# A change to a kernel

A Trainium2 kernel in raw Bass. Each change is traced through the code before it is run; then its result is given, and at the end why.

## The inputs

From the reference program:

~~~python
kernel_name = 'mk_conv_attn_hybrid_d2_conv_nchw256_r2_dcbaa4'
~~~

The reference program's inputs, by name, type and shape:

~~~text
x: float32 [4, 128, 32, 32]
L0_conv_Wq: float32 [16, 128]
L0_conv_bq: float32 [16]
L0_conv_Wk: float32 [16, 128]
L0_conv_bk: float32 [16]
L0_conv_Wv: float32 [128, 128]
L0_conv_bv: float32 [128]
L0_conv_gamma: float32 [1]
L1_attn_qkv_w: float32 [128, 2048]
L1_attn_qkv_b: float32 [2048]
L1_attn_lunchbox: float32 [128, 32]
L1_attn_proj_w: float32 [1024, 128]
L1_attn_proj_b: float32 [128]
L1_ffn_router_w: float32 [8, 128]
L1_ffn_w1: float32 [8, 341, 128]
L1_ffn_w2: float32 [8, 128, 341]
L1_ffn_w3: float32 [8, 341, 128]
~~~

## The kernel

This version passes the check below. Parts that the changes do not touch are left out, as marked.

~~~python
from contextlib import ExitStack
import concourse.bass as bass
from concourse import mybir
ALU = mybir.AluOpType
ACT = mybir.ActivationFunctionType
AX_X = mybir.AxisListType.X
F32 = mybir.dt.float32
F32R = mybir.dt.float32r
BF16 = mybir.dt.bfloat16
I32 = mybir.dt.int32
P = 128
C_IDENT = 0
C_LOW = 128
C_RANK = 129
C_BASE = 137
C_TILE = 145
FFN_MAX = 72
C_ROW = C_TILE + FFN_MAX
C_DIGIT = C_ROW + 1
C_IOTA = C_DIGIT + FFN_MAX
C_HIGH = C_IOTA + P
C_COLS = C_HIGH + 16
class Uses:
    def __init__(self, filled, drained, total, **first):
        self.filled, self.drained, self.total, self.first = filled, drained, total, first
    def before(self, i, use, n=0):
        return i * self.total + (self.first[use] + n + 1)
    def after(self, i, use, n=0):
        return i * self.total + (self.first[use] + n + 2)
    def full(self, i, use, n=0):
        return i * self.total + (self.first[use] + n + 1)
def conv_attn_moe_kernel(nc, x, cst, tri, tokid, pad_ids, wqk, bqk, wvT, bvB, gammaB, wq, bq, lunch, wvD, bvD, wp, bpB,
                         routerT, w13, w2T, out):
    IMAGES, C, N = x.shape
    TILES = N // P
    TOKENS = IMAGES * N
    DQK = 16
    STACK = 4 * DQK
    HEADS = wp.shape[1]
    EXPERTS = routerT.shape[1]
    HID2 = w13.shape[2]
    HID = HID2 // 2
    CHUNK = -(-HID // 3)
    REGION = TOKENS
    FFN_TILES = 2 * TOKENS // P + EXPERTS
    assert FFN_TILES == FFN_MAX
    RESULTS = 2 * TOKENS + 2 * EXPERTS * P
    HALVES = 2 * IMAGES
    SLOTS8 = 8
    GROUPS = FFN_TILES // SLOTS8
    assert GROUPS % 2 == 1
    AHEAD = 6
    H13 = 170
    W_A = HID2 // 2 + 1
    SLOTS = pad_ids.shape[0] * pad_ids.shape[1]
    HALF = N // 2
    VCOLS = C + 1
    RING = 4
    SCATTERS_FIRST = 12
    PAIRS = HEADS // 2
    ids_dram = nc.dram_tensor("ids_dram", [SLOTS, 1], I32, kind="Internal").ap()
    ln2_dram = nc.dram_tensor("ln2_dram", [TOKENS, C], F32, kind="Internal").ap()
    y_dram = nc.dram_tensor("y_dram", [RESULTS, C], F32, kind="Internal").ap()
    with ExitStack() as ctx:
        def sb(name, shape, dt=F32):
            return ctx.enter_context(nc.sbuf_tensor(name + "_sb", shape, dt))
        def psum(name, shape):
            return ctx.enter_context(nc.psum_tensor(name, shape, F32))
        def sem(name):
            return ctx.enter_context(nc.semaphore(name))
# ... lines 71 to 117 left out
        def by_stride(half, h):
            return half[:].rearrange("c (k p) -> c p k", k=HEADS)[:, h * (P // 2):(h + 1) * (P // 2), :]
# ... lines 120 to 133 left out
        prob = sb("prob", [P, TILES, EXPERTS])
        tie = sb("tie", [P, TILES, EXPERTS])
        others = sb("others", [P, TILES, EXPERTS])
        lesser = sb("lesser", [P, TILES])
        second = sb("second", [P, TILES])
        pick = sb("pick", [P, 2, TILES, EXPERTS])
        both = sb("both", [P, TILES, EXPERTS], BF16)
        gates = sb("gates", [P, 2, IMAGES * TILES])
        base = sb("base", [P, EXPERTS])
        tok = sb("tok", [P, IMAGES - 1, 2 * TILES], I32)
        slots = sb("slots", [P, IMAGES - 1, 2 * TILES], I32)
        counts_before = sb("counts_before", [P, EXPERTS])
        counts = sb("counts", [P, EXPERTS])
        packed = sb("packed", [P, EXPERTS])
        last_place = sb("last_place", [P, 2, 2 * TILES])
        last_int = sb("last_int", [P, 2, 2 * TILES], I32)
        ids_f = sb("ids_f", [P, FFN_TILES])
        counts_i = sb("counts_i", [P, EXPERTS], I32)
        n_tiles = sb("n_tiles", [P, EXPERTS])
        some_ends, more_ends, ends = (sb(name, [P, EXPERTS]) for name in ("some_ends", "more_ends", "ends"))
        past = sb("past", [1, FFN_TILES, EXPERTS])
        ended = sb("ended", [P, EXPERTS])
        tile_at = sb("tile_at", [P, 3])
        tile_row = sb("tile_row", [P, 1], I32)
        expert_f = sb("expert_f", [1, FFN_TILES])
        word_f = sb("word_f", [1, GROUPS])
        words = sb("words", [1, 1 + GROUPS], I32)
        table = sb("table", [1, GROUPS], I32)
        ids_rows = sb("ids_rows", [FFN_TILES, P], I32)
        ids_rows_f = sb("ids_rows_f", [FFN_TILES, P])
        ids = sb("ids", [P, FFN_TILES], I32)
        id_slot = sb("id_slot", [P, SLOTS8], I32)
        tok_slot = sb("tok_slot", [P, SLOTS8], I32)
        x_hi = [sb(f"x_hi{b}", [P, P], F32R) for b in range(2)]
        x_lo = [sb(f"x_lo{b}", [P, P], F32R) for b in range(2)]
        w2_s = [wq_s[0:CHUNK, :].rearrange("p (e c) -> p e c", c=C), wvD_s[0:CHUNK], xc[0:CHUNK, :].rearrange("p (e c) -> p e c", c=C)]
        spare, used = probs[:].rearrange("p m n -> p (m n)"), [0]
        def place(cols):
            used[0] += cols
            assert used[0] <= TILES * N
            return spare[:, used[0] - cols:used[0]]
        w13_raw = spare[:, 0:W13]
        of_place = xt[:].rearrange("p n c -> p (n c)").bitcast(BF16).rearrange("p (s q) -> p s q", q=P)
        of_tile = spare[:, W13:W13 + TILES * 3 * FFN_TILES].bitcast(BF16).rearrange("p (s k t) -> p s k t", k=3, t=FFN_TILES)
        x_rows = [place(C) for _ in range(SLOTS8)]
        y_rows = [place(C) for _ in range(SLOTS8)]
        silu1 = [place(HID) for _ in range(2)]
        hidden = [place(3 * CHUNK) for _ in range(2)]
        hiddenT = [place(3 * P).rearrange("p (k n) -> p k n", n=P) for _ in range(2)]
        y_in = probs[:].rearrange("p m n -> p (m n)").rearrange("p (h k n c) -> p h k n c", k=2, n=4, c=C)
        y_out = [place_of[:, 4 * h:4 * h + 4, :].rearrange("p n c -> p (n c)") for place_of in (t1, ln1, ln2, xt) for h in range(2)]
        bank_a = [psum(f"bank_a{h}", [P, 512]) for h in range(2)]
        bank_s = [psum(f"bank_s{h}", [P, N]) for h in range(2)]
        bank_c = [psum(f"bank_c{h}", [P, 512]) for h in range(2)]
        loaded = {n: sem(f"{n}_loaded") for n in ("cst", "wqk", "wv", "attn", "router", "w2", "tok")}
        x_loaded, w13_loaded, w13_parts = sem("x_loaded"), sem("w13_loaded"), sem("w13_parts")
        ids_cleared = sem("ids_cleared")
        consts_made, pool_made = sem("consts_made"), sem("pool_made")
        K = TILES // 2
        A = [Uses(sem("a_filled0"), sem("a_drained0"), 7 + TILES, qk=0, xt=1, v=2, scores=3, rows=3 + TILES, turned=4 + TILES, ln2=5 + TILES, route=6 + TILES),
             Uses(sem("a_filled1"), sem("a_drained1"), 6 + TILES, qk=0, xt=1, v=2, scores=3, rows=3 + TILES, turned=4 + TILES, ln2=5 + TILES)]
        S = [Uses(sem("s_filled0"), sem("s_drained0"), K + 1 + HEADS // 2, scores=0, rank=K, vh=K + 1),
             Uses(sem("s_filled1"), sem("s_drained1"), K + HEADS // 2, scores=0, vh=K)]
        Cb = [Uses(sem("c_filled0"), sem("c_drained0"), K + 3, pv=0, ln1=K, qsum=K + 1, attn=K + 2),
              Uses(sem("c_filled1"), sem("c_drained1"), K + 3, pv=0, ln1=K, bias=K + 1, attn=K + 2)]
        def routed(bank, i, use):
            past = isinstance(i, int) and i == IMAGES - 1
            first = bank.first["turned" if "turned" in bank.first else "rank"]
            return i + 1, use, -first if past else 0
        stack_step, max_step = sem("stack_step"), sem("max_step")
        norm_step, gate_step = sem("norm_step"), sem("gate_step")
        rstd_ready, exp_ready = sem("rstd_ready"), sem("exp_ready")
        ln2_stored, ids_stored = sem("ln2_stored"), sem("ids_stored")
        STACK_STEPS, MAX_STEPS, NORM_STEPS, GATE_STEPS = 2, 4, 16, 23
        LN1_STEP, SECOND_STEP, BOTH_STEP, SLOT_STEP = 8, 6, 11, 15
        LN2_STEP = (12, 16)
        setup, den_ready, tok_step = sem("setup"), sem("den_ready"), sem("tok_step")
        heads_made, vh_high, lnT_high, lnT_low = sem("heads_made"), sem("vh_high"), sem("lnT_high"), sem("lnT_low")
        wv_turned, wv_high, g_step, bias_ready = sem("wv_turned"), sem("wv_high"), sem("g_step"), sem("bias_ready")
        G_STEPS = 3
        MAX_BESIDE = [[], [], [0], [1], [2], [3], [4, 5], [6, 7]]
        table_ready, table_step = sem("table_ready"), sem("table_step")
        rows_ready, ids_loaded, ids_exact, ids_turned = sem("rows_ready"), sem("ids_loaded"), sem("ids_exact"), sem("ids_turned")
        w13_low = sem("w13_low")
        ids_ready, placed = sem("ids_ready"), sem("placed")
        slot_ready = sem("slot_ready")
        gathered = [sem(f"gathered{k}") for k in range(SLOTS8)]
        scattered = [sem(f"scattered{k}") for k in range(SLOTS8)]
        x_turned, x_hi_ready, x_lo_ready = sem("x_turned"), sem("x_hi_ready"), sem("x_lo_ready")
        h13_ready, silu_ready, hidden_ready = sem("h13_ready"), sem("silu_ready"), sem("hidden_ready")
        hidden_turned, hiddenT_ready = sem("hidden_turned"), sem("hiddenT_ready")
        y_ready, y_kept = sem("y_ready"), sem("y_kept")
        y_loaded = [sem(f"y_loaded{h}") for h in range(HALVES)]
        y_added, y_scaled, y_turned = sem("y_added"), sem("y_scaled"), sem("y_turned")
        out_kept, out_stored = sem("out_kept"), sem("out_stored")
        def experts_loop(eng, tile, begin=lambda group, groups: None):
            def body(first, groups):
                for j in range(groups * SLOTS8):
                    tile(first + j, j % SLOTS8, j)
            begin(0, 1)
            body(0, 1)
            for g in range((GROUPS - 3) // 2):
                begin(g * 2 + 1, 2)
                body(g * (2 * SLOTS8) + SLOTS8, 2)
            begin(GROUPS - 2, 2)
            body((GROUPS - 2) * SLOTS8, 2)
        def at_least(eng, s, value):
            if not isinstance(value, int) or value > 0:
                eng.wait_ge(s, value)
        def gathered_value(t, k):
            return (t - k) * (16 // SLOTS8) + 16
        scattered_value = gathered_value
        ident = cst_s[:, C_IDENT:C_IDENT + P]
        block = ctx.enter_context(nc.Block())
        @block.sync
        def _(sp):
            sp.dma_start(xc[:], x[0]).then_inc(x_loaded, 16)
            sp.dma_start(wqk_s[:], wqk).then_inc(loaded["wqk"], 16)
            sp.dma_start(vec_s[:, 0:1], bqk).then_inc(loaded["wqk"], 16)
            sp.dma_start(vec_s[:, 1:2], gammaB).then_inc(loaded["wqk"], 16)
            sp.dma_start(cst_s[:], cst).then_inc(loaded["cst"], 16)
            sp.dma_start(tri_s[:], tri).then_inc(loaded["cst"], 16)
            sp.dma_start(wvT_s[:], wvT).then_inc(loaded["wv"], 16)
            sp.dma_start(bvB_s[:], bvB).then_inc(loaded["wv"], 16)
            for dst, src in ((wq_s, wq), (bq_s, bq), (lunch_s, lunch), (wvD_s, wvD), (bvD_s, bvD), (wp_raw, wp), (bpB_s, bpB)):
                sp.dma_start(dst if dst is wp_raw else dst[:], src).then_inc(loaded["attn"], 16)
            sp.dma_start(routerT_s[:], routerT).then_inc(loaded["router"], 16)
            sp.dma_start(tok[:, 0, :], tokid).then_inc(loaded["tok"], 16)
            sp.dma_start(ids_dram.rearrange("(a b) c -> a (b c)", b=pad_ids.shape[1]), pad_ids).then_inc(ids_cleared, 16)
            def store_ln2(i):
                sp.wait_ge(norm_step, i * NORM_STEPS + NORM_STEPS)
                sp.dma_start(ln2_dram[bass.ds(i * N, N), :].rearrange("(n p) c -> p n c", p=P), ln2[:]).then_inc(ln2_stored, 16)
            def load_x(i):
                sp.wait_ge(A[1].filled, A[1].full(i - 1, "v"))
                sp.dma_start(xc[:], x[bass.ds(i, 1)].rearrange("i c n -> c (i n)")).then_inc(x_loaded, 16)
            load_x(1)
            for i in range(IMAGES - 2):
                store_ln2(i)
                load_x(i + 2)
            store_ln2(IMAGES - 2)
            for c in Cb:
                sp.wait_ge(c.filled, c.full(IMAGES - 1, "pv", K - 1))
            sp.dma_start(w13_raw, w13.rearrange("p e h -> p (e h)")).then_inc(w13_loaded, 16)
            for c in Cb:
                sp.wait_ge(c.filled, c.full(IMAGES - 1, "attn"))
            for k in range(3):
                sp.dma_start(w2_s[k], w2T[:, k]).then_inc(loaded["w2"], 16)
            store_ln2(IMAGES - 1)
            sp.wait_ge(ln2_stored, 16 * IMAGES + 16)
            for k in range(SLOTS8):
                sp.wait_ge(scattered[k], 16 * GROUPS)
            for h in range(HALVES):
                for k in range(2):
                    rows = y_dram[k * TOKENS + h * HALF:k * TOKENS + (h + 1) * HALF, :]
                    sp.dma_start(y_in[:, h, k], rows.rearrange("(n p) c -> p n c", p=P)).then_inc(y_loaded[h], 16)
            for h in range(HALVES):
                sp.wait_ge(out_kept, h + 1)
                sp.dma_start(out[h // 2, :, h % 2 * HALF:(h % 2 + 1) * HALF], y_out[h]).then_inc(out_stored, 16)
            sp.wait_ge(out_stored, 16 * HALVES)
        @block.tensor
        def _(pe):
            def mm(bank, lhsT, rhs, start=True, stop=True):
                return nc.tensor.matmul(bank, lhsT, rhs, start=start, stop=stop)
            def project_qk(i):
                pe.wait_ge(x_loaded, i * 16 + 16)
                for h in range(2):
                    pe.wait_ge(A[h].drained, A[h].before(i, "qk"))
                    mm(bank_a[h][:, :], wqk_s[:], xc[:, h * HALF:(h + 1) * HALF]).then_inc(A[h].filled, 1)
# ... lines 302 to 308 left out
            def project_v(i):
                for h in range(2):
                    pe.wait_ge(A[h].drained, A[h].before(i, "v"))
                    for j in range(4):
                        n = 4 * h + j
                        last = mm(bank_a[h][:, j * C:(j + 1) * C], xc[:, n * P:(n + 1) * P], wvT_s[:])
                    last.then_inc(A[h].filled, 1)
            def scores_by_query(i, n):
                if n == 0:
                    pe.wait_ge(stack_step, i * STACK_STEPS + (STACK_STEPS + 1))
                for h in range(2):
                    pe.wait_ge(A[h].drained, A[h].before(i, "scores", n))
                    mm(bank_a[h][:, :], q_stack[0:STACK, n * P:(n + 1) * P],
                       k_stack[0:STACK, h * HALF:(h + 1) * HALF]).then_inc(A[h].filled, 1)
            def max_rows(i):
                pe.wait_ge(max_step, i * MAX_STEPS + MAX_STEPS)
                for h in range(2):
                    pe.wait_ge(A[h].drained, A[h].before(i, "rows"))
                    for j in range(4):
                        last = nc.tensor.transpose(bank_a[h][0:STACK + 2, j * P:(j + 1) * P], max_cols[:, 4 * h + j, :], ident)
                    last.then_inc(A[h].filled, 1)
            def scores_by_key(i, m):
                if m == 0:
                    for h in range(2):
                        pe.wait_ge(A[h].drained, A[h].after(i, "rows"))
                s = S[m % 2]
                pe.wait_ge(s.drained, s.before(i, "scores", m // 2))
                for h in range(2):
                    last = mm(bank_s[m % 2][:, h * HALF:(h + 1) * HALF], k_stack[:, m * P:(m + 1) * P],
                              q_stack[:, h * HALF:(h + 1) * HALF])
                last.then_inc(s.filled, 1)
# ... lines 340 to 349 left out
            def turn_half(bank, src, h):
                for j in range(4):
                    last = nc.tensor.transpose(bank[:, j * C:(j + 1) * C], src[:, 4 * h + j, :], ident)
                return last
            def turn_ln1(i, h):
                pe.wait_ge(norm_step, i * NORM_STEPS + LN1_STEP // 2 * (h + 1))
                pe.wait_ge(Cb[h].drained, Cb[h].before(i, "ln1"))
                turn_half(bank_c[h], ln1, h).then_inc(Cb[h].filled, 1)
# ... lines 358 to 364 left out
            def head_sums(i):
                for h in range(2):
                    pe.wait_ge(Cb[h].drained, Cb[h].after(i, "ln1"))
                for hd in range(HEADS):
                    last = mm(bank_c[0][:, 2 * hd:2 * hd + 2], wq_s[:, hd * P:(hd + 1) * P], ln1_sum[:, :])
                last.then_inc(Cb[0].filled, 1)
            def head_values(i, hd):
                s = S[hd % 2]
                pe.wait_ge(s.drained, s.before(i, "vh", hd // 2))
                if hd == 0:
                    pe.wait_ge(lnT_high, 2 * i + 2)
                for n, (w, t) in enumerate(((wv_hi, lnT_hi), (wv_lo, lnT_hi), (wv_hi, lnT_lo))):
                    if hd == 0 and n == 2:
                        pe.wait_ge(lnT_low, 2 * i + 2)
                    for h in range(2):
                        last = mm(bank_s[hd % 2][:, h * HALF:(h + 1) * HALF], w[:, hd * C:(hd + 1) * C], t[:, h * HALF:(h + 1) * HALF],
                                  start=(n == 0), stop=(n == 2))
                last.then_inc(s.filled, 1)
            def biases(i):
                pe.wait_ge(g_step, i * G_STEPS + G_STEPS)
                pe.wait_ge(Cb[1].drained, Cb[1].before(i, "bias"))
                mm(bank_c[1][:, 0:HEADS], wp_sum[:], g_bv[:]).then_inc(Cb[1].filled, 1)
            def project_heads(i, pair, ks):
                h, r = pair // 2, pair % 2
                if ks.start == 0:
                    for s in S:
                        pe.wait_ge(s.drained, s.after(i, "vh", pair))
                    if r == 0:
                        pe.wait_ge(Cb[h].drained, Cb[h].before(i, "attn"))
                dst = bank_c[h][:, r * 2 * P:(r + 1) * 2 * P]
                for k in ks:
                    for n, (w, v) in enumerate(((wp_hi, vh_hi), (wp_lo, vh_hi), (wp_hi, vh_lo))):
                        last = mm(dst, w[:, k, :], v[:, 2 * r:2 * r + 2, k * P:(k + 1) * P],
                                  start=(k == 0 and n == 0), stop=(k == HEADS - 1 and n == 2))
                if r == 1 and ks.stop == HEADS:
                    last.then_inc(Cb[h].filled, 1)
            def turn_out(i, h):
                pe.wait_ge(Cb[h].drained, Cb[h].after(i, "attn"))
                pe.wait_ge(A[h].drained, A[h].before(*routed(A[h], i, "turned")))
                for j in range(4):
                    n = 4 * h + j
                    last = nc.tensor.transpose(bank_a[h][:, j * C:(j + 1) * C], outT[:, n * P:(n + 1) * P], ident)
                last.then_inc(A[h].filled, 1)
            def turn_ln2(i, h):
                pe.wait_ge(norm_step, i * NORM_STEPS + LN2_STEP[h])
                pe.wait_ge(A[h].drained, A[h].before(*routed(A[h], i, "ln2")))
                turn_half(bank_a[h], ln2, h).then_inc(A[h].filled, 1)
            def route(i, h):
                if h == 0:
                    pe.wait_ge(A[0].drained, A[0].before(*routed(A[0], i, "route")))
                pe.wait_ge(A[h].drained, A[h].after(*routed(A[h], i, "ln2")))
                for n in range(4 * h, 4 * h + 4):
                    last = mm(bank_a[0][:, n * EXPERTS:(n + 1) * EXPERTS], lnT[:, n * P:(n + 1) * P], routerT_s[:])
                if h == 1:
                    last.then_inc(A[0].filled, 1)
            def rank(i):
                pe.wait_ge(gate_step, i * GATE_STEPS + BOTH_STEP)
                pe.wait_ge(S[0].drained, S[0].before(*routed(S[0], i, "rank")))
                W = TILES * EXPERTS
                flat = both[:].rearrange("p n e -> p (n e)")
                mm(bank_s[0][:, 0:W], tri_s[:, 0:P], flat, stop=False)
                for n in range(1, TILES):
                    mm(bank_s[0][:, n * EXPERTS:W], tri_s[:, P:2 * P], flat[:, 0:W - n * EXPERTS], start=False, stop=False)
                for n in range(TILES):
                    last = mm(bank_s[0][:, W:W + EXPERTS], tri_s[:, P:2 * P], both[:, n, :], start=False, stop=(n == TILES - 1))
                last.then_inc(S[0].filled, 1)
            def pass_routing():
                for bank, uses in ((A[0], 3), (A[1], 2), (S[0], 1)):
                    pe.wait_ge(bank.drained, bank.before(0, "rank" if bank is S[0] else "turned"))
                    pe.sem_inc(bank.filled, uses)
                    pe.sem_inc(bank.drained, uses)
            def image(i, first=False, last=False):
                for n in range(TILES):
                    weigh_values(i, n)
                    if first and n == 0:
                        pass_routing()
                    if not first and n == 0:
                        turn_out(i - 1, 1)
                    if not first and n == 3:
                        for h in range(2):
                            turn_ln2(i - 1, h)
                    if not first and n == 4:
                        for h in range(2):
                            route(i - 1, h)
                if not last:
                    project_qk(i + 1)
                    project_xt(i + 1)
                turn_ln1(i, 0)
                if not first:
                    rank(i - 1)
                turn_ln1(i, 1)
                if not last:
                    project_v(i + 1)
                head_values(i, 0)
                head_sums(i)
                head_values(i, 1)
                for hd in range(2, HEADS):
                    if not last:
                        for n in MAX_BESIDE[hd]:
                            scores_by_query(i + 1, n)
                    head_values(i, hd)
                    if hd == 2:
                        biases(i)
                    if hd == 3:
                        project_heads(i, 0, range(HEADS))
                    if hd == 5:
                        project_heads(i, 1, range(HEADS))
                if not last:
                    max_rows(i + 1)
                turn_out(i, 0)
                for k in range(HEADS):
                    project_heads(i, 2 + k // 4, range(k % 4 * 2, k % 4 * 2 + 2))
                    if not last:
                        scores_by_key(i + 1, k)
                if last:
                    turn_out(i, 1)
            pe.wait_ge(loaded["wqk"], 48)
            project_qk(0)
            pe.wait_ge(loaded["cst"], 32)
            project_xt(0)
            pe.wait_ge(loaded["wv"], 32)
            project_v(0)
            pe.wait_ge(consts_made, 4)
            for n in range(TILES):
                scores_by_query(0, n)
            turn_wv()
            max_rows(0)
            pe.wait_ge(wv_high, 3)
            for m in range(TILES):
                scores_by_key(0, m)
            pe.wait_ge(loaded["router"], 16)
            pe.wait_ge(heads_made, 7)
            image(0, first=True)
            for i in range(1, IMAGES - 1):
                image(i)
            image(IMAGES - 1, last=True)
            for h in range(2):
                turn_ln2(IMAGES - 1, h)
                route(IMAGES - 1, h)
            rank(IMAGES - 1)
            def turn_x(t, k):
                at_least(pe, x_lo_ready, t - 1)
                pe.wait_ge(gathered[k], gathered_value(t, k))
                nc.tensor.transpose(bank_a[k % 2][:, 0:P], x_rows[k], ident).then_inc(x_turned, 1)
            def hidden13(t, k, e):
                pe.wait_ge(x_lo_ready, t + 1)
                at_least(pe, hidden_ready, t - 1)
                hi, lo = x_hi[k % 2], x_lo[k % 2]
                for h, cols in enumerate((slice(0, W_A), slice(W_A, HID2))):
                    dst = bank_s[k % 2][:, H13 + cols.start:H13 + cols.stop]
                    for n, (x_part, w_part) in enumerate(((hi, w13_hi), (hi, w13_lo), (lo, w13_hi))):
                        last = mm(dst, x_part[:], w_part.rearrange("p (e h) -> p e h", h=HID2)[:, bass.ds(e, 1), cols].rearrange("p a h -> p (a h)"), start=(n == 0), stop=(n == 2))
                last.then_inc(h13_ready, 1)
            def turn_hidden(t, k):
                pe.wait_ge(hidden_ready, t + 1)
                at_least(pe, hiddenT_ready, t)
                for c in range(3):
                    last = nc.tensor.transpose(bank_c[0][0:CHUNK, c * P:(c + 1) * P], hidden[k % 2][:, c * CHUNK:(c + 1) * CHUNK], ident)
                last.then_inc(hidden_turned, 1)
            def result(t, k, e):
                pe.wait_ge(hiddenT_ready, t + 1)
                at_least(pe, y_kept, t)
                for c in range(3):
                    rows = min(CHUNK, HID - c * CHUNK)
                    last = mm(bank_c[1][:, 0:C], hiddenT[k % 2][0:rows, c, :],
                              w2_s[c][0:rows, bass.ds(e, 1), :].rearrange("p a c -> p (a c)"), start=(c == 0), stop=(c == 2))
                last.then_inc(y_ready, 1)
            def tile(t, k, j):
                hidden13(t, k, experts[j + 2])
                if not isinstance(t, int) or t + 2 < FFN_TILES:
                    turn_x(t + 2, (k + 2) % SLOTS8)
                if not isinstance(t, int) or t >= 1:
                    turn_hidden(t - 1, (k - 1) % SLOTS8)
                if not isinstance(t, int) or t >= 2:
                    result(t - 2, (k - 2) % SLOTS8, experts[j])
            experts = []
            def load_experts(group, groups):
                bits = (EXPERTS - 1).bit_length()
                numbers = nc.values_load_multi_w_load_instructions(table[0:1, bass.ds(group, groups)], engines=[mybir.EngineType.PE],
                                                                   min_val=0, max_val=EXPERTS ** (SLOTS8 + 2) - 1)[1]
                experts[:] = [(number >> (bits * j)) & (EXPERTS - 1) for n, number in enumerate(numbers)
                              for j in range(2 if n else 0, SLOTS8 + 2)]
            pe.wait_ge(placed, 1)
            for c in range(2 * TILES):
                last = mm(bank_c[0][:, 0:3 * FFN_TILES], of_place[:, c, :], of_tile[:, c].rearrange("p k t -> p (k t)"),
                          start=(c == 0), stop=(c == 2 * TILES - 1))
            last.then_inc(ids_turned, 1)
            pe.wait_ge(ids_exact, 1)
            nc.tensor.transpose(bank_c[1][:, 0:FFN_TILES], ids_rows_f[:], cst_s[0:FFN_TILES, C_IDENT:C_IDENT + FFN_TILES]).then_inc(ids_turned, 1)
            pe.wait_ge(table_ready, 1)
            pe.wait_ge(w13_low, 2)
            pe.wait_ge(loaded["w2"], 48)
            turn_x(0, 0)
            turn_x(1, 1)
            experts_loop(pe, tile, load_experts)
            turn_hidden(FFN_TILES - 1, SLOTS8 - 1)
# ... lines 561 to 572 left out
        def _(act):
# ... lines 574 to 586 left out
            def max_rows(i):
                for h in range(2):
                    act.wait_ge(A[h].filled, A[h].full(i, "rows"))
                    nc.scalar.copy(q_stack[STACK:STACK + 2, h * HALF:(h + 1) * HALF],
                                   bank_a[h][STACK:STACK + 2, :]).then_inc(A[h].drained, 1)
            def exps(i, m):
                s = S[m % 2]
                act.wait_ge(s.filled, s.full(i, "scores", m // 2))
                nc.scalar.activation(probs[:, m, :], bank_s[m % 2][:, :], ACT.Exp, scale=DQK ** -0.5).then_inc(s.drained, 1)
            def split_w13(part):
                act.wait_ge(w13_loaded, 16)
                for c in Cb:
                    act.wait_ge(c.filled, c.full(IMAGES - 1, "attn"))
                nc.scalar.copy(w13_hi[:, part], w13_raw[:, part]).then_inc(w13_parts, 1)
# ... lines 601 to 614 left out
            def keep_head_values(i):
                act.wait_ge(g_step, i * G_STEPS + 2)
                for hd in range(HEADS):
                    s = S[hd % 2]
                    act.wait_ge(s.filled, s.full(i, "vh", hd // 2))
                    nc.scalar.activation(vh_hi[:, hd % RING, :], bank_s[hd % 2][:, :], ACT.Copy, scale=g_head[:, hd:hd + 1]).then_inc(vh_high, 1)
            def keep_ln2T(i, h):
                act.wait_ge(A[h].filled, A[h].full(*routed(A[h], i, "ln2")))
                nc.scalar.copy(lnT[:, h * HALF:(h + 1) * HALF], bank_a[h][:, :]).then_inc(A[h].drained, 1)
            def gate_exps(i):
                act.wait_ge(gate_step, i * GATE_STEPS + SECOND_STEP)
                nc.scalar.activation(prob[:].rearrange("p n e -> p (n e)"), logit[:].rearrange("p n e -> p (n e)"), ACT.Exp)
                nc.scalar.activation(second[:], lesser[:], ACT.Exp).then_inc(exp_ready, 1)
# ... lines 628 to 656 left out
            def silu(t, k):
                act.wait_ge(h13_ready, t + 1)
                at_least(act, hidden_ready, t - 1)
                nc.scalar.activation(silu1[k % 2], bank_s[k % 2][:, H13:H13 + HID], ACT.Silu).then_inc(silu_ready, 1)
            def high_part(t, k):
                act.wait_ge(x_turned, t + 1)
                at_least(act, h13_ready, t - 1)
                nc.scalar.copy(x_hi[k % 2][:], bank_a[k % 2][:, 0:P]).then_inc(x_hi_ready, 1)
            def keep_y(t, k):
                act.wait_ge(y_ready, t + 1)
                if not isinstance(t, int) or t >= SLOTS8:
                    act.wait_ge(scattered[k], scattered_value(t, k) - 16)
                nc.scalar.copy(y_rows[k], bank_c[1][:, 0:C]).then_inc(y_kept, 1)
# ... lines 670 to 686 left out
        def _(dve):
            V = nc.vector
            def step(ins, s, start, n):
                ins.then_inc(s, 1)
                dve.wait_ge(s, start + n)
            def bcast_e(ap):
                return ap.unsqueeze(2).broadcast_to([P, TILES, EXPERTS])
            def make_stacks(i):
                for h in range(2):
                    dve.wait_ge(A[h].drained, A[h].after(i, "qk"))
                for k, (dst, lo) in enumerate(((q_stack, 0), (k_stack, STACK))):
                    rows = slice(lo, lo + STACK)
                    V.scalar_tensor_tensor(out=dst[0:STACK, :], in0=qk_hi[rows, :].bitcast(F32), scalar=cst_s[rows, C_LOW:C_LOW + 1],
                                           in1=qk_sum[rows, :], op0=ALU.mult, op1=ALU.add).then_inc(stack_step, 1)
            def keep_v(i):
                for h in range(2):
                    dve.wait_ge(A[h].filled, A[h].full(i, "v"))
                    V.scalar_tensor_tensor(out=v_ext[:, 4 * h:4 * h + 4, 0:C], in0=bank_a[h][:, :].rearrange("p (n c) -> p n c", c=C),
                                           scalar=vec_s[:, 1:2], in1=gbv[:].unsqueeze(1).broadcast_to([P, 4, C]),
                                           op0=ALU.mult, op1=ALU.add).then_inc(A[h].drained, 1)
            def row_max(i, n):
                for h in range(2):
                    dve.wait_ge(A[h].filled, A[h].full(i, "scores", n))
                    V.reduce_max(row_max2[:, n, h:h + 1], bank_a[h][:, :], AX_X).then_inc(A[h].drained, 1)
            def negate_max(i):
                s0 = i * MAX_STEPS
                for h in range(2):
                    dve.wait_ge(A[h].drained, A[h].after(i, "scores", TILES - 1))
                step(V.tensor_reduce(neg_max[:], row_max2[:], AX_X, ALU.max, negate=True), max_step, s0, 1)
                step(V.tensor_copy(neg_max_hi[:], neg_max[:]), max_step, s0, 2)
                V.tensor_copy(max_cols[:, :, STACK], neg_max_hi[:].bitcast(F32)).then_inc(max_step, 1)
                V.tensor_tensor(max_cols[:, :, STACK + 1], neg_max[:], neg_max_hi[:].bitcast(F32), ALU.subtract).then_inc(max_step, 1)
# ... lines 719 to 732 left out
            def normalise(i, src, dst, tiles, which):
                dve.wait_ge(rstd_ready, i * 4 + (which + 1))
                for n in range(tiles.start, tiles.stop):
                    last = V.tensor_scalar(dst[:, n, :], src(n), mean_var[:, n, 0:1], rstd[:, n:n + 1], ALU.subtract, ALU.mult)
                last.then_inc(norm_step, 1)
# ... lines 738 to 743 left out
            def head_weights(i):
                s0 = i * G_STEPS
                dve.wait_ge(Cb[0].filled, Cb[0].full(i, "qsum"))
                V.tensor_reduce(qsum[:], bank_c[0][:, 0:2 * HEADS].rearrange("p (h t) -> p h t", t=2), AX_X, ALU.add).then_inc(Cb[0].drained, 1)
                dve.wait_ge(Cb[0].drained, Cb[0].after(i, "qsum"))
                step(V.tensor_tensor(qsum[:], qsum[:], nbq[:], ALU.add), g_step, s0, 1)
                step(V.tensor_scalar(g_head[:], qsum[:], lunch_sum[:, 0:1], None, ALU.mult), g_step, s0, 2)
                V.tensor_tensor(g_bv[:], g_head[:], bvD_s[:], ALU.mult).then_inc(g_step, 1)
            def low_lnT(i):
                for h in range(2):
                    dve.wait_ge(lnT_high, 2 * i + h + 1)
                    V.tensor_tensor(by_stride(lnT_lo, h), bank_c[h][:, :].rearrange("c (p k) -> c p k", k=HEADS),
                                    by_stride(lnT_hi, h).bitcast(F32), ALU.subtract).then_inc(lnT_low, 1)
            def low_head_values(i, hd):
                s = S[hd % 2]
                dve.wait_ge(vh_high, i * HEADS + (hd + 1))
                V.scalar_tensor_tensor(out=vh_lo[:, hd % RING, :], in0=bank_s[hd % 2][:, :], scalar=g_head[:, hd:hd + 1],
                                       in1=vh_hi[:, hd % RING, :].bitcast(F32), op0=ALU.mult, op1=ALU.subtract).then_inc(s.drained, 1)
            def keep_bias(i):
                dve.wait_ge(Cb[1].filled, Cb[1].full(i, "bias"))
                V.tensor_scalar(out_bias[:], bank_c[1][:, 0:HEADS], bp_col[:, 0:1], None, ALU.add).then_inc(Cb[1].drained, 1)
            def keep_outT(i, h):
                if h == 0:
                    dve.wait_ge(Cb[1].drained, Cb[1].after(i, "bias"))
                dve.wait_ge(Cb[h].filled, Cb[h].full(i, "attn"))
                V.tensor_tensor(outT[:, h * HALF:(h + 1) * HALF].rearrange("c (n p) -> c n p", p=P), bank_c[h][:, :].rearrange("c (n p) -> c n p", p=P),
                                out_bias[:, 4 * h:4 * h + 4].unsqueeze(2).broadcast_to([P, 4, P]), ALU.add).then_inc(Cb[h].drained, 1)
            def linear_attended(i, h):
                use = routed(A[h], i, "turned")
                dve.wait_ge(A[h].filled, A[h].full(*use))
                V.tensor_tensor(t2[:, i * TILES + 4 * h:i * TILES + 4 * h + 4, :], bank_a[h][:, :].rearrange("p (n c) -> p n c", c=C),
                                t1[:, 4 * h:4 * h + 4, :], ALU.add).then_inc(A[h].drained, 1)
                dve.wait_ge(A[h].drained, A[h].after(*use))
                for n in range(4 * h, 4 * h + 4):
                    last = V.bn_stats(stats[:, n, :], t2[:, i * TILES + n, :])
                last.then_inc(norm_step, 1)
                norm_vars(i, slice(4 * h, 4 * h + 4), 8 + 4 * h, 1e-5)
            def norm2(i, h):
                if h == 0:
                    dve.wait_ge(ln2_stored, 16 * i + 16)
                normalise(i, lambda n: t2[:, i * TILES + n, :], ln2, slice(4 * h, 4 * h + 4), 2 + h)
# ... lines 785 to 788 left out
                done = [from_step]
                def at(ins):
                    done[0] += 1
                    step(ins, gate_step, i * GATE_STEPS, done[0])
                return at
            def shift_logits(i):
                at = gate_chain(i, 0)
                psl = bank_a[0][:, 0:TILES * EXPERTS].rearrange("p (n e) -> p n e", e=EXPERTS)
                dve.wait_ge(A[0].filled, A[0].full(*routed(A[0], i, "route")))
                at(V.tensor_reduce(mx, psl, AX_X, ALU.max))
                V.tensor_tensor(logit[:], psl, bcast_e(mx), ALU.subtract).then_inc(A[0].drained, 1)
                dve.wait_ge(A[0].drained, A[0].after(*routed(A[0], i, "route")))
            def pick_equal_to_max(at, src, k):
                at(V.scalar_tensor_tensor(out=tie[:], in0=src, scalar=0.0, in1=rev, op0=ALU.is_equal, op1=ALU.mult))
                at(V.tensor_reduce(wmax, tie[:], AX_X, ALU.max))
                at(V.tensor_tensor(pick[:, k], tie[:], bcast_e(wmax), ALU.is_equal))
            def pick_first(i):
                at = gate_chain(i, 1)
                pick_equal_to_max(at, logit[:], 0)
                at(V.scalar_tensor_tensor(out=others[:].rearrange(flat), in0=pick[:, 0].rearrange(flat), scalar=-3.0e38,
                                          in1=logit[:].rearrange(flat), op0=ALU.mult, op1=ALU.add))
            def pick_second(i):
                at = gate_chain(i, 5)
                at(V.tensor_reduce(lesser[:], others[:], AX_X, ALU.max))
                at(V.tensor_tensor(others[:], others[:], bcast_e(lesser[:]), ALU.subtract))
                pick_equal_to_max(at, others[:], 1)
                at(V.tensor_tensor(both[:], pick[:, 0], pick[:, 1], ALU.add))
            def set_gates(i):
                at = gate_chain(i, SLOT_STEP)
                g = [gates[:, k, bass.ds(i * TILES, TILES)] for k in range(2)]
                at(V.tensor_reduce(z, prob[:], AX_X, ALU.add))
                at(V.reciprocal(z, z))
                at(V.tensor_tensor(second[:], second[:], z, ALU.mult))
                at(V.tensor_tensor(den, z, second[:], ALU.add))
                at(V.tensor_scalar(den, den, 1e-9, None, ALU.add))
                at(V.reciprocal(den, den))
                at(V.tensor_tensor(g[0], z, den, ALU.mult))
                at(V.tensor_tensor(g[1], second[:], den, ALU.mult))
            def keep_ranks(i):
                at = gate_chain(i, BOTH_STEP)
                W = TILES * EXPERTS
                dve.wait_ge(exp_ready, i + 1)
                dve.wait_ge(S[0].filled, S[0].full(*routed(S[0], i, "rank")))
                at(V.tensor_tensor(logit[:], bank_s[0][:, 0:W].rearrange("p (n e) -> p n e", e=EXPERTS),
                                   base[:].unsqueeze(1).broadcast_to([P, TILES, EXPERTS]), ALU.add))
                V.tensor_tensor(base[:], bank_s[0][:, W:W + EXPERTS], base[:], ALU.add).then_inc(S[0].drained, 1)
            def set_slots(i):
                at = gate_chain(i, BOTH_STEP + 1)
                at(V.tensor_tensor(pick[:], pick[:], logit[:].unsqueeze(1).broadcast_to([P, 2, TILES, EXPERTS]), ALU.mult))
                slot_f = small[:, 6:8, :].rearrange("p k n -> p (k n)")
                at(V.tensor_reduce(slot_f, pick[:].rearrange("p k n e -> p (k n) e"), AX_X, ALU.add))
                at(V.tensor_copy(slots[:, i, :], slot_f))
            def image(i, first=False, last=False):
                half_a, half_b, t1_tile = slice(0, 4), slice(4, 8), lambda n: t1[:, n, :]
                for n in range(TILES):
                    attended(i, n)
                    if n >= 1:
                        t1_stats(i, n - 1)
                    if n == 0 and not first:
                        linear_attended(i - 1, 1)
                    if n == 1 and not first:
                        norm2(i - 1, 1)
                    if n == 4:
                        norm_vars(i, half_a, 0, 1e-5)
                    if n == 5:
                        if not first:
                            shift_logits(i - 1)
                        normalise(i, t1_tile, ln1, half_a, 0)
                    if n == 6 and not first:
                        pick_first(i - 1)
                t1_stats(i, TILES - 1)
                norm_vars(i, half_b, 4, 1e-5)
                if not first:
                    pick_second(i - 1)
                normalise(i, t1_tile, ln1, half_b, 1)
                if not first:
                    keep_ranks(i - 1)
                low_lnT(i)
                if not last:
                    make_stacks(i + 1)
                if not first:
                    set_slots(i - 1)
                head_weights(i)
                if not last:
                    keep_v(i + 1)
                low_head_values(i, 0)
                low_head_values(i, 1)
                for hd in range(2, HEADS):
                    if not last:
                        for n in MAX_BESIDE[hd]:
                            row_max(i + 1, n)
                    if hd == 3:
                        keep_bias(i)
                    low_head_values(i, hd)
                if not last:
                    negate_max(i + 1)
                keep_outT(i, 0)
                linear_attended(i, 0)
                if not first and not last:
                    set_gates(i - 1)
                keep_outT(i, 1)
                norm2(i, 0)
            V.memset(max_cols[:], 0.0).then_inc(consts_made, 1)
            V.memset(v_ext[:, :, C:VCOLS], 1.0).then_inc(consts_made, 1)
            V.memset(k_stack[STACK:STACK + 2, :].bitcast(F32), 1.0).then_inc(consts_made, 1)
            for bank in (*A, *S, *Cb):
                dve.sem_inc(bank.drained, 1)
            for s, by in ((stack_step, 1), (ln2_stored, 16)):
                dve.sem_inc(s, by)
            dve.wait_ge(loaded["wqk"], 48)
            dve.wait_ge(loaded["cst"], 32)
            dve.wait_ge(loaded["wv"], 32)
            V.tensor_scalar(gbv[:], bvB_s[:], vec_s[:, 1:2], None, ALU.mult).then_inc(consts_made, 1)
            dve.wait_ge(consts_made, 4)
            make_stacks(0)
            keep_v(0)
            for n in range(TILES):
                row_max(0, n)
            negate_max(0)
            dve.wait_ge(loaded["attn"], 16 * 7)
            V.tensor_scalar(nbq[:], bq_s[:], float(N), None, ALU.mult).then_inc(heads_made, 1)
            V.tensor_reduce(lunch_sum[:], lunch_s[:], AX_X, ALU.add).then_inc(setup, 1)
            V.tensor_copy(base[:], cst_s[:, C_BASE:C_BASE + EXPERTS]).then_inc(setup, 1)
            dve.wait_ge(setup, 2)
            V.tensor_scalar(lunch_sum[:], lunch_sum[:], float(max(P, lunch.shape[1])) ** -0.5, None, ALU.mult).then_inc(heads_made, 1)
            V.tensor_reduce(wp_sum[:], wp_raw.rearrange("p k c -> p c k"), AX_X, ALU.add).then_inc(heads_made, 1)
            V.tensor_copy(wp_hi[:], wp_raw).then_inc(heads_made, 1)
            dve.wait_ge(heads_made, 4)
            V.tensor_tensor(wp_lo[:], wp_raw, wp_hi[:].bitcast(F32), ALU.subtract).then_inc(heads_made, 1)
            dve.wait_ge(wv_high, 3)
            for h in range(2):
                V.tensor_tensor(wv_lo[:, h * HALF:(h + 1) * HALF], bank_c[h][:, :], wv_hi[:, h * HALF:(h + 1) * HALF].bitcast(F32), ALU.subtract).then_inc(heads_made, 1)
            image(0, first=True)
            for i in range(1, IMAGES - 1):
                image(i)
            image(IMAGES - 1, last=True)
            linear_attended(IMAGES - 1, 1)
            norm2(IMAGES - 1, 1)
            set_gates(IMAGES - 2)
            shift_logits(IMAGES - 1)
            pick_first(IMAGES - 1)
            pick_second(IMAGES - 1)
            def ready_token(t, k):
                V.tensor_scalar(tok_slot[:, k:k + 1], ids[:, bass.ds(t, 1)], TOKENS - 1, None, ALU.bitwise_and).then_inc(slot_ready, 1)
            def ready_result(t, k):
                if not isinstance(t, int) or t >= SLOTS8:
                    dve.wait_ge(scattered[k], scattered_value(t, k) - 16)
                V.tensor_scalar(id_slot[:, k:k + 1], ids[:, bass.ds(t, 1)], 0, None, ALU.bitwise_or)
            marks = [0]
            def then(ins):
                marks[0] += 1
                step(ins, table_step, 0, marks[0])
            then(V.tensor_tensor(counts_before[:], base[:], cst_s[:, C_BASE:C_BASE + EXPERTS], ALU.subtract))
            W = TILES * EXPERTS
            dve.wait_ge(S[0].filled, S[0].full(*routed(S[0], IMAGES - 1, "rank")))
            then(V.tensor_tensor(counts[:], bank_s[0][:, W:W + EXPERTS], counts_before[:], ALU.add))
            then(V.tensor_scalar(counts_i[:], counts[:], float(P - 1), None, ALU.add))
            then(V.tensor_scalar(counts_i[:], counts_i[:], P.bit_length() - 1, None, ALU.arith_shift_right))
            then(V.tensor_copy(n_tiles[:], counts_i[:]))
            sums, far = [n_tiles, some_ends, more_ends, ends], 1
            for src, dst in zip(sums[:-1], sums[1:]):
                V.tensor_copy(dst[:, 0:far], src[:, 0:far])
                then(V.tensor_tensor(dst[:, far:EXPERTS], src[:, far:EXPERTS], src[:, 0:EXPERTS - far], ALU.add))
                far *= 2
            at_row = cst_s[:, C_ROW:C_ROW + 1]
            expert, before, row = (tile_at[:, k:k + 1] for k in range(3))
            then(V.tensor_scalar(ended[:], ends[:], at_row, None, ALU.is_le))
            then(V.tensor_reduce(expert, ended[:], AX_X, ALU.add))
            then(V.tensor_tensor(ended[:], ended[:], n_tiles[:], ALU.mult))
            then(V.tensor_reduce(before, ended[:], AX_X, ALU.add))
            then(V.tensor_tensor(row, at_row, before, ALU.subtract))
            then(V.scalar_tensor_tensor(out=row, in0=expert, scalar=float(REGION // P), in1=row, op0=ALU.mult, op1=ALU.add))
            V.tensor_copy(tile_row[:], row).then_inc(rows_ready, 1)
            then(V.tensor_tensor(packed[:], ends[:], n_tiles[:], ALU.subtract))
            then(V.scalar_tensor_tensor(out=packed[:], in0=packed[:], scalar=float(P), in1=counts_before[:], op0=ALU.mult, op1=ALU.add))
            at = gate_chain(IMAGES - 1, BOTH_STEP)
            V.tensor_tensor(others[:], bank_s[0][:, 0:W].rearrange("p (n e) -> p n e", e=EXPERTS),
# ... lines 966 to 985 left out
            F = FFN_TILES
# ... lines 987 to 1010 left out
            def low_part(t, k):
                dve.wait_ge(x_hi_ready, t + 1)
                V.tensor_tensor(x_lo[k % 2][:], bank_a[k % 2][:, 0:P], x_hi[k % 2][:].bitcast(F32), ALU.subtract).then_inc(x_lo_ready, 1)
            def multiply(t, k):
                dve.wait_ge(silu_ready, t + 1)
                at_least(dve, hidden_turned, t - 1)
                V.tensor_tensor(hidden[k % 2][:, 0:HID], silu1[k % 2], bank_s[k % 2][:, H13 + HID:H13 + HID2], ALU.mult).then_inc(hidden_ready, 1)
            def keep_hiddenT(t, k):
                dve.wait_ge(hidden_turned, t + 1)
                at_least(dve, y_ready, t - 1)
                V.tensor_copy(hiddenT[k % 2][0:CHUNK], bank_c[0][0:CHUNK, 0:3 * P].rearrange("p (k n) -> p k n", n=P)).then_inc(hiddenT_ready, 1)
# ... lines 1022 to 1042 left out
            def keep_out(h):
                dve.wait_ge(y_turned, h + 1)
                V.tensor_copy(y_out[h], bank_a[h % 2][:, :]).then_inc(out_kept, 1)
# ... lines 1046 to 1051 left out
        def _(pool):
            G = nc.gpsimd
            G.memset(minus_half[:], -0.5).then_inc(pool_made, 1)
            pool.wait_ge(pool_made, 1)
            def rstds(i, which):
                tiles, step_ready = slice(4 * (which % 2), 4 * (which % 2) + 4), (3, 7, 11, 15)[which]
                pool.wait_ge(norm_step, i * NORM_STEPS + step_ready)
                G.tensor_tensor(rstd[:, tiles], var_eps[:, tiles], minus_half[:, tiles], ALU.pow).then_inc(rstd_ready, 1)
# ... lines 1060 to 1090 left out
            def scatter(t, k):
                pool.wait_ge(y_kept, t + 1)
                G.indirect_dma_start(y_dram, bass.IndirectOffsetOnAxis(ap=id_slot[:, k:k + 1], axis=0), y_rows[k], None).then_inc(scattered[k], 16)
            def tile(t, k, j):
                if not isinstance(t, int) or t + AHEAD < FFN_TILES:
                    gather(t + AHEAD, (k + AHEAD) % SLOTS8)
                scatter(t, k)
# ... lines 1098 to 1106 left out
def host_layout(np, ml, d):
# ... lines 1108 to 1125 left out
    cst = np.concatenate([ident, low, np.tile(experts - e, (P, 1)), np.tile(e * tokens, (P, 1)), np.tile(np.arange(FFN_MAX), (P, 1)),
                          np.arange(P)[:, None], np.tile(float(experts) ** (np.arange(FFN_MAX) % 8), (P, 1)),
                          np.tile(np.arange(P), (P, 1)), np.tile(tok[0] // P + (images - 1) * n // P, (P, 1))], 1).astype(np.float32)
    rows = np.arange(P)
    pad = [np.tile(2 * tokens + P * k + rows, tokens // P) for k in range(experts)]
# ... lines 1131 to 1137 left out
    return {
# ... lines 1139 to 1141 left out
        "wvT": f["L0_conv_Wv"].T, "bvB": np.tile(f["L0_conv_bv"], (P, 1)), "gammaB": np.tile(f["L0_conv_gamma"], (P, 1)),
# ... lines 1143 to 1146 left out
        "bpB": np.tile(f["L1_attn_proj_b"], (P, 1)), "routerT": f["L1_ffn_router_w"].T,
# ... lines 1148 to 1150 left out
_ORDER = ["x", "cst", "tri", "tokid", "pad_ids", "wqk", "bqk", "wvT", "bvB", "gammaB", "wq", "bq", "lunch", "wvD", "bvD", "wp",
          "bpB", "routerT", "w13", "w2T"]
def kernel(**inputs):
# ... lines 1154 to 1160 left out
    for name in _ORDER:
        a = np.ascontiguousarray(layout[name])
        arrays[f"in_{name}_dram"] = a
        args.append(nc.dram_tensor(f"in_{name}_dram", a.shape, mybir.dt.from_np(a.dtype), kind="ExternalInput").ap())
    shape = inputs["x"].shape
    flat = (shape[0], shape[1], shape[2] * shape[3])
    args.append(nc.dram_tensor("out_0_dram", flat, F32, kind="ExternalOutput").ap())
# ... lines 1168 to 1171 left out
~~~

## The check

Each version is built for the chip and then run in the instruction-level simulator with its race detector on. The run must end, and the outputs must be finite and agree with the reference within bounds. A version can fail by a data race, a semaphore race, a deadlock, NaN or inf, wrong values, a read of memory that it has not written, or a refusal by the build. The simulator fills memory that was never written with NaN and refuses most reads of bytes that still belong to an earlier tile. The race detector takes semaphore waits and drains, with what follows from them, as order. Queue order serves between TensorE's matmuls and transposes, except in the row-tile case below; on another engine it does not order a compute instruction's write after an earlier compute instruction's read, whatever the distance. It also counts as data races, when nothing orders them, two engines on one PSUM bank and 32-partition quadrant, reads included; two matmuls from different row tiles of one tiling mode into one bank and quadrant; and two Pool instructions in which different Q7 cores both read or both write the same 16 partitions, the cores being counted from each operand's start partition. A wait on an engine's compute instruction covers its earlier compute instructions. Most reads of SBUF or PSUM bytes last written under another tensor's name are refused, padding included.

## Change 1, to the kernel above

~~~diff
--- before.py
+++ after.py
@@ -211,7 +211,6 @@
         heads_made, vh_high, lnT_high, lnT_low = sem("heads_made"), sem("vh_high"), sem("lnT_high"), sem("lnT_low")
         wv_turned, wv_high, g_step, bias_ready = sem("wv_turned"), sem("wv_high"), sem("g_step"), sem("bias_ready")
         G_STEPS = 3
-        MAX_BESIDE = [[], [], [0], [1], [2], [3], [4, 5], [6, 7]]
         table_ready, table_step = sem("table_ready"), sem("table_step")
         rows_ready, ids_loaded, ids_exact, ids_turned = sem("rows_ready"), sem("ids_loaded"), sem("ids_exact"), sem("ids_turned")
         w13_low = sem("w13_low")
@@ -455,29 +454,39 @@
                 turn_ln1(i, 1)
                 if not last:
                     project_v(i + 1)
+                def beside(n):
+                    if not last:
+                        scores_by_query(i + 1, n)
                 head_values(i, 0)
                 head_sums(i)
                 head_values(i, 1)
-                for hd in range(2, HEADS):
-                    if not last:
-                        for n in MAX_BESIDE[hd]:
-                            scores_by_query(i + 1, n)
-                    head_values(i, hd)
-                    if hd == 2:
-                        biases(i)
-                    if hd == 3:
-                        project_heads(i, 0, range(HEADS))
-                    if hd == 5:
-                        project_heads(i, 1, range(HEADS))
+                beside(0)
+                head_values(i, 2)
+                biases(i)
+                beside(1)
+                head_values(i, 3)
+                beside(2)
+                project_heads(i, 0, range(0, 5))
+                beside(3)
+                project_heads(i, 0, range(5, HEADS))
+                head_values(i, 4)
+                beside(4)
+                head_values(i, 5)
+                beside(5)
+                project_heads(i, 1, range(0, 5))
+                beside(6)
+                project_heads(i, 1, range(5, HEADS))
+                head_values(i, 6)
+                beside(7)
+                head_values(i, 7)
                 if not last:
                     max_rows(i + 1)
-                turn_out(i, 0)
                 for k in range(HEADS):
                     project_heads(i, 2 + k // 4, range(k % 4 * 2, k % 4 * 2 + 2))
                     if not last:
                         scores_by_key(i + 1, k)
-                if last:
-                    turn_out(i, 1)
+                    if k == 1:
+                        turn_out(i, 0)
             pe.wait_ge(loaded["wqk"], 48)
             project_qk(0)
             pe.wait_ge(loaded["cst"], 32)
@@ -866,22 +875,33 @@
                 low_lnT(i)
                 if not last:
                     make_stacks(i + 1)
-                if not first:
-                    set_slots(i - 1)
                 head_weights(i)
                 if not last:
                     keep_v(i + 1)
+                def beside(n):
+                    if not last:
+                        row_max(i + 1, n)
                 low_head_values(i, 0)
+                beside(0)
+                if not first:
+                    set_slots(i - 1)
                 low_head_values(i, 1)
-                for hd in range(2, HEADS):
-                    if not last:
-                        for n in MAX_BESIDE[hd]:
-                            row_max(i + 1, n)
-                    if hd == 3:
-                        keep_bias(i)
-                    low_head_values(i, hd)
+                beside(1)
+                low_head_values(i, 2)
+                beside(2)
+                low_head_values(i, 3)
+                keep_bias(i)
+                beside(3)
+                beside(4)
+                low_head_values(i, 4)
+                beside(5)
+                low_head_values(i, 5)
+                beside(6)
+                beside(7)
                 if not last:
                     negate_max(i + 1)
+                low_head_values(i, 6)
+                low_head_values(i, 7)
                 keep_outT(i, 0)
                 linear_attended(i, 0)
                 if not first and not last:
~~~

### Trace

1. The diff, hunk by hunk.
- Hunk 1 removes `MAX_BESIDE`; both of its uses go in the later hunks.
- Hunk 2 (TensorE `image`) unrolls the head loop. `scores_by_query(i + 1, n)` (`bank_a`, `A[h]`) moves earlier. `project_heads` for pairs 0 and 1 (`bank_c[0]`) is split into `range(0, 5)` and `range(5, HEADS)`. `turn_out(i, 0)` (`bank_a[0]`, `A[0]`, `Cb[0]`) moves into the k loop at `k == 1`. The lines `if last: turn_out(i, 1)` are removed.
- Hunk 3 (VectorE `image`) moves `set_slots` (`gate_step`), `row_max` (`A[h]`), `keep_bias` (`Cb[1]`) and `negate_max` (`max_step`) among the `low_head_values` calls (`S`, `vh_high`).

2. Numbers. `MAX_BESIDE` has 8 entries covering tiles 0 to 7, so HEADS = 8 and TILES = 8, N = 1024. `FFN_TILES` = 72 = 2·TOKENS/128 + EXPERTS. The outputs `y_out` number 8 = HALVES, so IMAGES = 4, TOKENS = 4096, EXPERTS = 8, which gives 64 + 8 = 72. `A[1]` has total 6 + 8 = 14, with rows = 11, turned = 12, ln2 = 13. `A[0]` has total 15.

3. Who calls `turn_out(·, 1)` after the change? The only printed call left is `if not first and n == 0: turn_out(i - 1, 1)` at the top of `image`. It runs for i = 1, 2, 3 and serves images 0, 1, 2. For image 3 the caller was the removed `if last: turn_out(i, 1)`. The added lines contain only `if k == 1: turn_out(i, 0)`. After `image(IMAGES - 1, last=True)` TensorE runs `turn_ln2`, `route` and `rank`; no `turn_out` stands there. The transposes of `outT[:, 512:1024]` into `bank_a[1]` for image 3, and their `last.then_inc(A[h].filled, 1)`, are no longer issued.

4. Counting `A[1].filled`. Cycle 0: qk, xt, v, 8 scores and rows give 12; `pass_routing` adds 2, giving 14. Cycle c holds the front uses of image c and the routed uses of image c − 1, since `routed` returns `i + 1`. Cycles 1, 2, 3 add 14 each, so the count is 56 once `turn_ln2(2, 1)` has run in `image(3)`. In `image(3, last=True)` `project_qk`, `project_xt`, `project_v`, `beside` and `max_rows` are all skipped, so nothing else increments it.

5. The wait. After its `image(IMAGES - 1, last=True)` VectorE calls `linear_attended(IMAGES - 1, 1)`. There `routed(A[1], 3, "turned")` gives (4, "turned", −12), and `full` is 4·14 + (12 − 12 + 1) = 57. So `dve.wait_ge(A[h].filled, A[h].full(*use))` needs 57 while the count stands at 56. In the passing code the removed call supplied the 57th increment.

6. Can a later increment meet it? The next increment of `A[1].filled` is in `turn_ln2(3, 1)`. It first waits `pe.wait_ge(norm_step, i * NORM_STEPS + LN2_STEP[h])` = 48 + 16 = 64. The steps 13 to 16 of image 3 come from `linear_attended(3, 1)` (its `bn_stats` increment and `norm_vars` from 12) and `norm2(3, 1)`, all behind the wait of step 5 in VectorE's stream; `norm_step` stops at 60. It also waits on `A[1].drained` ≥ `before(4, "ln2", −12)` = 56 + 13 − 12 + 1 = 58, while drained stands at 1 + 56 = 57 and its next increment is the add in `linear_attended(3, 1)`. TensorE waits on VectorE, VectorE on TensorE. `sp` stops at `store_ln2(3)`, which needs `norm_step` ≥ 64. The run cannot end.

7. Is there an earlier cycle in the new order? TensorE order for a middle image: hv0, `head_sums`, hv1, s0, hv2, `biases`, s1, hv3, s2, ph0a, s3, ph0b, hv4, s4, hv5, s5, ph1a, s6, ph1b, hv6, s7, hv7, `max_rows`. VectorE: `head_weights`, `keep_v`, l0, r0, `set_slots`, l1, r1, l2, r2, l3, `keep_bias`, r3, r4, l4, r5, l5, r6, r7, `negate_max`, l6, l7. TensorE needs: s0 after `keep_v`; s(n) after r(n−1); hv(d) after l(d−2); `biases` after `head_weights`; ph0a after `head_weights`, l0, l1; ph1a after l2, l3. VectorE needs: `head_weights` after `head_sums`; r(n) after s(n); l(d) after hv(d) through ScalarE; `keep_bias` after `biases`. Walking: r0 needs s0 (needs `keep_v`, `make_stacks`, both earlier). hv2 needs l0; s1 needs r0; hv3 needs l1; r1 needs s1; s2 needs r1; l2, r2, l3 follow; s3 needs r2; r3, then s4 after hv4 (needs l2); r4; l4; hv5 needs l3; s5 needs r4; r5; l5; s6 needs r5; hv6 needs l4; s7 needs r6; hv7 needs l5; `max_rows` needs `negate_max`. Each need lies earlier in the other stream, so this stretch runs through.

8. The ring of 4 in `vh_hi`, `vh_lo`. Head 4 overwrites slot 0, which pair 0 reads (`2 * r:2 * r + 2`, r = 0). ScalarE's copy waits `s.full(i, "vh", 2)`, incremented by hv4's last matmul, which is issued after ph0b; the Trainium skill, page "PSUM — Partial Sum Buffer", states that matmuls start and complete in program order. Heads 6 and 7 take slots 2 and 3 after ph1b in the same way. `vh_lo` writes follow `vh_high`. The overwrite is ordered.

9. The split accumulation. Between ph0a and ph0b only s3 is issued, into `bank_a`; between ph1a and ph1b only s6. Neither touches `bank_c[0]`, so no `start=True` clears the open group's bits. The increment of `Cb[0].filled` needs `r == 1 and ks.stop == HEADS` and fires once, at ph1b.

10. `turn_out(i, 0)` at k = 1. It waits `Cb[0].after(i, "attn")` from `keep_outT(i, 0)`, which follows l7 and needs only ph1b. It waits `A[0].before` of "turned", met by ScalarE's `max_rows` copy, already awaited in `scores_by_key(i + 1, 0)`. The matmuls ahead of it need l4, l5 and `keep_bias`, all before `keep_outT`. ScalarE's `image` order is left out, so the place of `exps` is not traced; this move closes on the printed waits.

11. `set_slots(i - 1)` still follows `keep_ranks(i - 1)` and precedes `set_gates(i - 1)`, so `gate_step` runs 12, 13 to 15, 16 to 23 as before. It writes `small[:, 6:8, :]`, `pick` and `slots`; the instructions now ahead of it (`head_weights`, `keep_v`, l0, r0) touch none of these by their printed operands. `negate_max` keeps its waits on `A[h].drained`, and l6, l7 behind it touch `bank_s` and `vh_lo` only. `keep_bias` still precedes the `Cb[1].before(i, "attn")` wait it releases.

12. Weighing. Steps 7 to 11 show no race or cycle in images 0 to 2. Steps 3 to 6 show a wait for `A[1].filled` ≥ 57 that no reachable instruction can meet, on every schedule. The forecast is a deadlock at `linear_attended(3, 1)`, with TensorE stuck in `turn_ln2(3, 1)`.

Verdict before the run: it deadlocks (chance of passing: 2 in 100).

### Result

The version deadlocked.

~~~text
DeadlockException: Deadlock detected!
simulate(): machine quiescent with 21 timeline(s) still parked — deadlock:
  core 0 I-1772: parked on SemWait { wait: SyncWait { sync_type: semaphore, id: 127, ant_name: Some("norm_step"), wait_mode: sem_ge_imm, wait_value: Some(64), wait_reg: None }, receive_overhead_ns: 12 }
  core 0 I-6530: parked on SemWait { wait: SyncWait { sync_type: semaphore, id: 115, ant_name: Some("a_filled1"), wait_mode: sem_ge_imm, wait_value: Some(58), wait_reg: None }, receive_overhead_ns: 8 }
  core 0 I-8143: parked on SemWait { wait: SyncWait { sync_type: semaphore, id: 115, ant_name: Some("a_filled1"), wait_mode: sem_ge_imm, wait_value: Some(57), wait_reg: None }, receive_overhead_ns: 7 }
[cut]
~~~

## Trying a fix

Steps 3 to 6 found it: `a_filled1` 57 is VectorE's wait in `linear_attended(3, 1)`, 58 matches the `keep_ln2T(3, 1)` wait, and `norm_step` 64 fits `turn_ln2(3, 1)` or `store_ln2(3)`; the cut message does not say which. The removed `turn_out(i, 1)` must return.

~~~diff
--- before.py
+++ after.py
@@ -488,4 +488,6 @@
                     if k == 1:
                         turn_out(i, 0)
+                if last:
+                    turn_out(i, 1)
             pe.wait_ge(loaded["wqk"], 48)
             project_qk(0)
~~~

The call after the k loop supplies the 57th `a_filled1` increment, so VectorE adds, `norm_step` reaches 64 and `turn_ln2(3, 1)` gives the 58th. It waits for `Cb[1]` after "attn", whose last matmuls the loop has issued by then. `turn_out(i, 0)` stays at `k == 1`. The remaining risk is a race in the reordered VectorE stretch through left-out lines, or a fault in the tail that the deadlock hid; the printed waits show neither. Chance of passing: 90 in 100.

The patched version passed the check.

The run confirms that the restored call closes the deadlock, and in the simulator no race or further fault shows behind it; the patched version was not run on a chip. The patch cures the fault by supplying the missing transposes and their increment. `turn_out(i, 0)` stays at `k == 1` and the rest of the reordering stays. No other printed place needs mending. No hunk was tested alone, so none is proven by itself.

## Why change 1 failed

The rule that decides the case comes from the code: every wait value must be reachable by increments that do not themselves depend on that wait. Before the change, the `if last:` branch protected the final image, for which no following `image` call exists to run `turn_out(i - 1, 1)`.

A chip would hang too (not run): the count is fixed by the code, and the Trainium skill, page "Debugging Trainium Hangs", names unsatisfiable semaphore waits as a cause of hangs.

The trace in hindsight. Steps 3 to 6 decided it. Some statements are false or incomplete, without effect on the outcome. Step 1 says `scores_by_query(i + 1, n)` moves earlier; that holds for tiles 2 to 6, while tiles 0, 1 and 7 keep their places among the `head_values` calls. Step 10 says `keep_outT(i, 0)` "needs only ph1b"; it also waits on `Cb[1].after(i, "bias")`, met by `keep_bias`. Step 11 says l6 and l7 "touch `bank_s` and `vh_lo` only"; they also read `g_head` and `vh_hi`. Step 10 also says the `A[0].before` wait of "turned" is met by ScalarE's `max_rows` copy; for the last image TensorE skips `max_rows`, and the value 4·15 + (12 − 12 + 1) = 61 comes from `shift_logits(IMAGES - 2)`. Its list of needs leaves out l6 and l7, for which `scores_by_key(i + 1, 0)` and `scores_by_key(i + 1, 1)` wait on `s.drained`; both stand before `keep_outT`. Step 6's "`norm_step` stops at 60" rests partly on the left-out `norm_vars`, and steps 7 and 10 on ScalarE's left-out `image` order. The patched version keeps all the reordering, which settles those doubts for the simulator alone.

To carry over. When a loop body is unrolled or reordered, list the `first` and `last` branches that were removed and check that the first and the final trip still have a producer for each semaphore value their consumers wait on.
